# A change to a kernel

A Trainium2 kernel in raw Bass. Each change is traced through the code before it is run; then its result is given, and at the end why.

## The inputs

From the reference program:

~~~python
kernel_name = 'mk_perceiver_d1_seqx_r8_67f90d'
~~~

The reference program's inputs, by name, type and shape:

~~~text
x: float32 [128, 32, 128]
ctx_1024: float32 [128, 257, 128]
fside_SxS2_0: float32 [32, 257]
L0_attn_Wq: float32 [128, 128]
L0_attn_bq: float32 [128]
L0_attn_Wk: float32 [128, 128]
L0_attn_bk: float32 [128]
L0_attn_Wv: float32 [128, 128]
L0_attn_bv: float32 [128]
L0_attn_Wo: float32 [128, 128]
L0_attn_bo: float32 [128]
L0_ffn_gate_w: float32 [128, 8]
L0_ffn_w1: float32 [8, 128, 256]
L0_ffn_b1: float32 [8, 256]
L0_ffn_w2: float32 [8, 256, 128]
L0_ffn_b2: float32 [8, 128]
L0_ffn_ln_g: float32 [8, 128]
L0_ffn_ln_b: float32 [8, 128]
~~~

## The kernel

This version passes the check below. Parts that the changes do not touch are left out, as marked.

~~~python
from contextlib import ExitStack
import concourse.bass as bass
from concourse import mybir
F32 = mybir.dt.float32
I32 = mybir.dt.int32
U32 = mybir.dt.uint32
ALU = mybir.AluOpType
ACT = mybir.ActivationFunctionType
AX = mybir.AxisListType
B, L, D = 128, 32, 128
S = 257
H, DK = 16, 8
NE, F = 8, 256
EPS_LN, EPS_EXPERT = 1e-5, 1e-6
SCALE = float(DK) ** -0.5
P = 128
# ... lines 17 to 19 left out
T = B // TB
# ... lines 21 to 25 left out
def perceiver_layer(nc, x, ctx, fmask, Wq, bq, Wk, bk, Wv, bv, Wo, bo, gate_w, w1, b1, w2, b2, ln_g, ln_b, out, stages=3):
    with ExitStack() as es:
        def sb(name, shape, dt=F32):
            return es.enter_context(nc.sbuf_tensor(name, shape, dt))
# ... lines 30 to 46 left out
        with ExitStack() as s0:
# ... lines 48 to 79 left out
            def _(dve):
# ... lines 81 to 84 left out
                dve.tensor_scalar(own_scaled[:, :, :, :], own_of[:, :, :].unsqueeze(3).to_broadcast([P, 2, HQ, L]), SCALE, None,
                                  ALU.mult).then_inc(dve_set, 1)
                dve.tensor_tensor(hh_of[:, :], own_of[:, 0, :], own_of[:, 1, :], ALU.add).then_inc(dve_set, 1)
                dve.wait_ge(dve_set, 3)
                dve.tensor_scalar(hh_scaled[:, :, :], hh_of[:, :].unsqueeze(2).to_broadcast([P, HQ, L]), SCALE, None,
                                  ALU.mult).then_inc(dve_set, 1)
# ... lines 91 to 97 left out
        with ExitStack() as s1:
# ... lines 99 to 193 left out
            def _(pool):
# ... lines 195 to 197 left out
                def half(t, h, first=False):
# ... lines 199 to 204 left out
                    for u in range(2):
                        i = pool.tensor_tensor(
                            Qbd[:, h, u, :, :].rearrange("p j (q l) -> p j q l", q=HQ),
                            Qt[:, :].rearrange("p (j l) -> p j l", j=HB).unsqueeze(2).to_broadcast([P, HB, HQ, L]),
                            own_scaled[:, u, :, :].unsqueeze(1).to_broadcast([P, HB, HQ, L]), ALU.mult)
# ... lines 210 to 213 left out
                    for j in range(HB):
                        i = pool.tensor_tensor(last_bd[:, h, j, :], last_rep[:, h, :], last_sel[:, j, :], ALU.mult)
# ... lines 216 to 227 left out
            def _(pe):
                def turn_keys(t, j, first=False):
# ... lines 230 to 232 left out
                    if not first:
                        pe.wait_ge(kt_sb, b)
                        if j % HB == 2 and not (isinstance(t, int) and t == 0 and j == 2):
# ... lines 236 to 302 left out
                def lagging(t, s):
                    fresh = isinstance(t, int) and t == 0
# ... lines 305 to 388 left out
            def _(dve):
# ... lines 390 to 400 left out
                def normalise2(t, h, first=False):
# ... lines 402 to 405 left out
                    dve.tensor_scalar(xn[:, :], xh[:, h, :], xmv[:, 0:1], xrs[:, 0:1], ALU.subtract, ALU.mult).then_inc(xn_sb, 1)
# ... lines 407 to 412 left out
                def keep_probs(t, s, first=False):
# ... lines 414 to 417 left out
                    dve.tensor_tensor(Et[:, s % 4, :, :, :].rearrange("p u k c -> p (u k c)"), ETP[s % 2][:, :],
                                      mask_T[:, :, :, :].rearrange("p u k c -> p (u k c)"), ALU.mult).then_inc(et_sb, 1)
                def keep_last(t, h):
                    m = 2 * t + h
                    dve.wait_ge(lastt_ps, m + 1)
                    if not (isinstance(t, int) and t == 0 and h == 0):
                        dve.wait_ge(av_full, m)
                    dve.tensor_tensor(last_Et[:, :], TURN[0:HB * NQ, :], mask_last[:, :], ALU.mult).then_inc(lastt_sb, 1)
# ... lines 426 to 428 left out
                def own_outputs(t, h):
# ... lines 430 to 432 left out
                    if not (isinstance(t, int) and t == 0):
                        if h == 0:
                            dve.wait_ge(o_t, t)
                    for q in range(HQ):
                        r = slice(32 * q, 32 * q + 32)
                        i = dve.tensor_tensor(
                            O_n[r, :, HB * NQ * h:HB * NQ * (h + 1)].rearrange("p d u -> p u d"),
                            AV[r, :, :].rearrange("p j (g c) -> p (j g) c", g=NQ)[:, :, DK * q:DK * q + DK],
                            rden[r, :].unsqueeze(2).to_broadcast([32, HB * NQ, DK]), ALU.mult)
                    i.then_inc(o_n, 1)
                def add_tile(t):
# ... lines 444 to 446 left out
                    xt = X[:, t, :] if isinstance(t, int) else X[:, bass.ds(t, 1), :].rearrange("p a c -> p (a c)")
# ... lines 448 to 493 left out
def attend(nc, es, X, ident, hh_of, hh_scaled, Wq, bq, Wk, bk, Wv, bv, Wo, bo):
    with ExitStack() as s2:
        def sb(name, shape, dt=F32):
            return s2.enter_context(nc.sbuf_tensor(name, shape, dt))
# ... lines 498 to 599 left out
        def tile_of(t):
            return X[:, t, :] if isinstance(t, int) else X[:, bass.ds(t, 1), :].rearrange("p a c -> p (a c)")
# ... lines 602 to 606 left out
        def later(t):
            return not (isinstance(t, int) and t == 0)
        with nc.Block() as block:
            @block.vector
            def _(dve):
# ... lines 612 to 623 left out
                def norm(t):
# ... lines 625 to 628 left out
                    for e in range(2):
                        i = dve.tensor_scalar(xn[:, e, :], xt[:, e * D:(e + 1) * D], mv[:, e, 0:1], rs[:, e:e + 1],
                                              ALU.subtract, ALU.mult)
# ... lines 632 to 650 left out
                def own(t, h):
# ... lines 652 to 655 left out
                    dve.tensor_tensor(Oc[:, :, HB * h:HB * h + HB, :].rearrange("p a b g -> p b a g"),
                                      PE_[h][:, :, :].rearrange("p j (a g) -> p j a g", g=NQ),
                                      hh_wide[:, :, :].rearrange("p q a -> p (q a)").unsqueeze(1).unsqueeze(3).to_broadcast(
                                          [P, HB, HQ * TB, NQ]), ALU.mult).then_inc(o_sb, 1)
# ... lines 660 to 685 left out
            def _(pool):
                def front(t):
# ... lines 688 to 690 left out
                    pool.tensor_tensor(Qbd[:, :, :, :], Qt[:, :, :].unsqueeze(2).to_broadcast([P, TB, HQ, L]),
                                       hh_scaled[:, :, :].unsqueeze(1).to_broadcast([P, TB, HQ, L]), ALU.mult).then_inc(q_bd, 1)
                def normalise(t, h):
# ... lines 694 to 697 left out
                    pool.tensor_tensor(En[:, h, :, :], E[:, h, :, :], sm[:, h, :].unsqueeze(2).to_broadcast([P, HB * NQ, L]),
                                       ALU.mult).then_inc(en_sb, 1)
# ... lines 700 to 823 left out
                                      Kbd[:, b, :, :].rearrange("p g s -> p (g s)"), start=True, stop=True)
                    i.then_inc(s_ps, 1)
                def turn_probs(t, h):
                    m = 2 * t + h
                    pe.wait_ge(en_sb, m + 1)
                    if later(t):
                        pe.wait_ge(o_sb, m - 1)
                    for j in range(HB):
                        i = pe.transpose(PE_[h][:, j, :], En[:, h, NQ * j:NQ * j + NQ, :].rearrange("p g s -> p (g s)"),
                                         ident[:, :])
                    i.then_inc(et_ps, 1)
                def weigh(t, h):
                    m = 2 * t + h
                    pe.wait_ge(et_sb, m + 1)
                    pe.wait_ge(v_bd[h], t + 1)
                    for j in range(HB):
                        i = pe.matmul(PE_[h][:, j, :], Vbd[:, HB * h + j, :], Et[:, h, j, :], start=True, stop=True)
                    i.then_inc(o_ps, 1)
                def project_out(t):
                    pe.wait_ge(o_sb, 2 * t + 2)
                    if later(t):
                        pe.wait_ge(x2, t)
                    for e in range(2):
                        for q in range(HQ):
                            a = TB * q + HQ * e
                            i = pe.matmul(PY[:, e * D:(e + 1) * D], Oc[:, a:a + HQ, :, :].rearrange("p a b g -> p (a b g)"),
                                          W["o"][:, :], start=(q == 0), stop=(q == HQ - 1))
                    i.then_inc(y_ps, 1)
                def body(t, more):
                    scores(t, 0)
                    scores(t, 1)
                    if more:
                        turn(t + 1)
                        project(t + 1)
                        values(t + 1, 0)
                        values(t + 1, 1)
                    turn_probs(t, 0)
                    weigh(t, 0)
                    turn_probs(t, 1)
                    weigh(t, 1)
                    project_out(t)
                turn(0)
                project(0)
                values(0, 0)
                values(0, 1)
                run(body, pe)
def mix_experts(nc, es, X, ident, gate_w, w1, b1, w2, b2, ln_g, ln_b, out):
    with ExitStack() as s3:
        def sb(name, shape, dt=F32):
            return s3.enter_context(nc.sbuf_tensor(name, shape, dt))
        def ps(name, shape):
            return s3.enter_context(nc.psum_tensor(name, shape, F32))
        def sem(name):
            return s3.enter_context(nc.semaphore(name))
        FH = F // P
        NP = NE // 2
        G = sb("G3", [P, NE])
        W1 = sb("W13", [P, NE, F])
        W2 = sb("W23", [P, NE, FH, D])
        b1_rows = sb("b1_rows", [NE * FH, P])
        b1c = sb("b1c", [P, NE * FH])
        b2r = sb("b2r", [P, NE, D])
        gr = sb("gr", [P, NE, D])
        b_rows = sb("b_rows", [NE, D])
        iota_i = sb("iota_i", [P, NE], I32)
        iota_f = sb("iota_f", [P, NE])
        neg_half = sb("neg_half3", [P, 8])
        stat = sb("stat3", [P, 2, 6])
        mv = sb("mv3", [P, 2, 2])
        var = sb("var3", [P, 2])
        rs = sb("rs3", [P, 2])
        xn = sb("xn3", [P, 2, D])
        xT = sb("xT3", [P, 2 * P])
        XB = sb("XB", [P, NE, 2, D])
        gs = sb("gs", [P, 2, NE])
        top = sb("top", [P, 2, 8])
        top_i = sb("top_i", [P, 2, 8], U32)
        top_f = sb("top_f", [P, 2, 2])
        gap = sb("gap", [P, 2])
        th = sb("th", [P, 2])
# ... lines 904 to 909 stand in the diff
        zstat = sb("zstat", [P, NP, 4, 6])
        zm = sb("zm", [P, 2, 8])
        zd = sb("zd", [P, 2, 8])
        zv = sb("zv", [P, 2, 8])
        zr = sb("zr", [P, 2, 8])
        zs = sb("zs", [P, 2, 8])
        zb = sb("zb", [P, 2, 8])
        Y = sb("Y", [P, 2, 4, D])
        U = sb("U", [P, 2, 4, D])
        acc = sb("acc", [P, 4, D])
        res = sb("res", [P, 2, D])
        Xo = sb("Xo", [P, 2 * D])
        PH = [ps(f"PH{i}", [P, FH, 2 * P]) for i in range(2)]
        PO = [ps(f"PO{i}", [P, 4, D]) for i in range(2)]
        PA = ps("PA3", [P, 512])
        PW = ps("PW3", [P, 512])
        PB = ps("PB3", [P, 2 * D])
        w_in, set_pool, set_pe, set_dve = sem("w_in3"), sem("set_pool3"), sem("set_pe3"), sem("set_dve3")
        n_stat, n_mv, n_var, n_rs, n_xn = sem("n_stat3"), sem("n_mv3"), sem("n_var3"), sem("n_rs3"), sem("n_xn3")
        xt_ps, xt_sb, xb_sb = sem("xt_ps3"), sem("xt_sb3"), sem("xb_sb3")
        g_ps, g_sb, t_max, t_idx, t_gap, t_th, t_pr, t_hot, w_sb = (sem(n) for n in (
            "g_ps", "g_sb", "t_max", "t_idx", "t_gap", "t_th", "t_pr", "t_hot", "w_sb"))
        wt_ps, wt_sb, b_ps = sem("wt_ps3"), sem("wt_sb3"), sem("b_ps3")
        h_ps, h_sb, o_ps = sem("h_ps3"), sem("h_sb3"), sem("o_ps3")
        z_sb, z_st, z_m, z_v, z_r, z_s, z_b, y_sb, u_sb, acc_sb = (sem(n) for n in (
            "z_sb", "z_st", "z_m", "z_v", "z_r", "z_s", "z_b", "y_sb3", "u_sb3", "acc_sb"))
        x_b, r1, x3 = sem("x_b"), sem("r1"), sem("x3")
        stored = sem("stored")
        def tile_of(t):
            return X[:, t, :] if isinstance(t, int) else X[:, bass.ds(t, 1), :].rearrange("p a c -> p (a c)")
        def later(t):
            return not (isinstance(t, int) and t == 0)
        def run(slots, eng):
            slots(0)
            slots(1)
            with eng.Fori(2, T - 1) as t:
                slots(t)
            slots(T - 1)
        block = s3.enter_context(nc.Block())
        @block.sync
        def _(sp):
            sp.dma_start(W1[:, :, :], w1.rearrange("e c f -> c e f")).then_inc(w_in, 16)
            sp.dma_start(G[:, :], gate_w).then_inc(w_in, 16)
            sp.dma_start(b1_rows[:, :], b1.rearrange("e (a f) -> (e a) f", a=FH)).then_inc(w_in, 16)
            for a in range(FH):
                sp.dma_start(W2[:, :, a, :], w2[:, a * P:(a + 1) * P, :].rearrange("e f d -> f e d")).then_inc(w_in, 16)
            sp.dma_start(b2r[:, :, :].rearrange("p e d -> p (e d)"),
                         b2.rearrange("e d -> (e d)").unsqueeze(0).to_broadcast([P, NE * D])).then_inc(w_in, 16)
            sp.dma_start(gr[:, :, :].rearrange("p e d -> p (e d)"),
                         ln_g.rearrange("e d -> (e d)").unsqueeze(0).to_broadcast([P, NE * D])).then_inc(w_in, 16)
            sp.dma_start(b_rows[:, :], ln_b).then_inc(w_in, 16)
            def keep(t):
                sp.wait_ge(x3, t + 1)
                for q in range(HQ):
                    sp.dma_start(out[bass.ds(TB * t, TB), :, :].rearrange("b (g q e) c -> q b g (e c)", g=NQ, q=HQ)[q],
                                 Xo[32 * q:32 * q + 32, :]).then_inc(stored, 16)
            keep(0)
            with sp.Fori(1, T) as t:
                keep(t)
            sp.wait_ge(stored, 16 * HQ * T)
        @block.gpsimd
        def _(pool):
            pool.iota(iota_i[:, :], pattern=[[1, NE]], base=0, channel_multiplier=0).then_inc(set_pool, 1)
            pool.memset(neg_half[:, :], -0.5).then_inc(set_pool, 1)
            pool.wait_ge(w_in, 16 * 8)
            pool.wait_ge(set_pool, 2)
            def power(t):
                pool.wait_ge(n_var, t + 1)
                if later(t):
                    pool.wait_ge(n_xn, t)
                pool.tensor_tensor(rs[:, :], var[:, :], neg_half[:, 0:2], ALU.pow).then_inc(n_rs, 1)
            def spread(t, p):
                pool.wait_ge(n_xn, t + 1)
                if later(t):
                    pool.wait_ge(z_sb, NP * (t - 1) + p + 1)
                pool.tensor_tensor(XB[:, 2 * p:2 * p + 2, :, :], xn[:, :, :].unsqueeze(1).to_broadcast([P, 2, 2, D]),
                                   b2r[:, 2 * p:2 * p + 2, :].unsqueeze(2).to_broadcast([P, 2, 2, D]), ALU.add).then_inc(xb_sb, 1)
            def inverse(t, q):
                pool.wait_ge(z_v, 2 * t + q + 1)
                pool.tensor_tensor(zr[:, q, :], zv[:, q, :], neg_half[:, :], ALU.pow).then_inc(z_r, 1)
            def gather(t, p):
                pool.wait_ge(u_sb, NP * t + p + 1)
                if p == 1:
                    pool.tensor_tensor(acc[:, :, :], U[:, 0, :, :], U[:, 1, :, :], ALU.add).then_inc(acc_sb, 1)
                else:
                    pool.wait_ge(acc_sb, (NP - 1) * t + p - 1)
                    pool.tensor_tensor(acc[:, :, :], acc[:, :, :], U[:, p % 2, :, :], ALU.add).then_inc(acc_sb, 1)
            def finish(t):
                pool.wait_ge(acc_sb, (NP - 1) * t + NP - 1)
                pool.tensor_tensor(res[:, :, :], acc[:, 0:2, :], acc[:, 2:4, :], ALU.add).then_inc(r1, 1)
                pool.wait_ge(x_b, t + 1)
                pool.wait_ge(r1, t + 1)
                if later(t):
                    pool.wait_ge(stored, 16 * HQ * t)
                pool.tensor_tensor(Xo[:, :], res[:, :, :].rearrange("p e d -> p (e d)"), tile_of(t), ALU.add).then_inc(x3, 1)
# ... lines 1005 to 1012 stand in the diff
                inverse(t, 0)
                if later(t):
# ... lines 1015 to 1031 stand in the diff
        @block.tensor
        def _(pe):
            def turn(t):
                pe.wait_ge(n_xn, t + 1)
                if later(t):
                    pe.wait_ge(g_sb, t)
                for e in range(2):
                    i = pe.transpose(PA[:, e * P:(e + 1) * P], xn[:, e, :], ident[:, :])
                i.then_inc(xt_ps, 1)
            def gates(t):
                for e in range(2):
                    i = pe.matmul(PA[:, 256 + NE * e:256 + NE * e + NE], xT[:, e * P:(e + 1) * P], G[:, :], start=True, stop=True)
                i.then_inc(g_ps, 1)
            def turn_weights(t):
                pe.wait_ge(w_sb, t + 1)
                if later(t):
                    pe.wait_ge(wt_sb, t)
                for e in range(2):
                    i = pe.transpose(PW[0:NE, e * P:(e + 1) * P], wt[:, e, :], ident[:, :])
                i.then_inc(wt_ps, 1)
            def mix_bias(t):
                pe.wait_ge(wt_sb, t + 1)
                if later(t):
                    pe.wait_ge(x_b, t)
                for e in range(2):
                    i = pe.matmul(PB[:, e * D:(e + 1) * D], wT[:, e * P:(e + 1) * P], b_rows[:, :], start=True, stop=True)
                i.then_inc(b_ps, 1)
            def first(t, x):
                n = NE * t + x
                if x == 0:
                    pe.wait_ge(xt_sb, t + 1)
                if not (isinstance(t, int) and t == 0 and x < 2):
                    pe.wait_ge(h_sb, n - 1)
                for a in range(FH):
                    i = pe.matmul(PH[x % 2][:, a, :], W1[:, x, a * P:(a + 1) * P], xT[:, :], start=True, stop=True)
                i.then_inc(h_ps, 1)
            def second(t, x):
                n = NE * t + x
                pe.wait_ge(h_sb, n + 1)
                p = x // 2
                if x % 2 == 0 and not (isinstance(t, int) and t == 0 and p < 2):
                    pe.wait_ge(z_sb, NP * t + p - 1)
                for e in range(2):
                    for a in range(FH):
                        i = pe.matmul(PO[p % 2][:, 2 * (x % 2) + e, :], hid[:, x % 2, a, e * P:(e + 1) * P], W2[:, x, a, :],
                                      start=(a == 0), stop=(a == FH - 1))
                i.then_inc(o_ps, 1)
            def slots(t):
                last = isinstance(t, int) and t == T - 1
                for x in range(NE):
                    first(t, x)
                    if x == 0:
                        gates(t)
                    if x == NE - 1 and not last:
                        turn(t + 1)
                    if x > 0:
# ... lines 1088 to 1096 stand in the diff
            pe.wait_ge(set_dve, 1)
            turn(0)
            run(slots, pe)
            second(T - 1, NE - 1)
        @block.scalar
        def _(act):
            def turned(t):
                act.wait_ge(xt_ps, t + 1)
                if later(t):
                    act.wait_ge(h_ps, NE * t)
                    act.wait_ge(g_ps, t)
                act.activation(xT[:, :], PA[:, 0:256], ACT.Copy).then_inc(xt_sb, 1)
            def gelu(t, x):
                n = NE * t + x
                act.wait_ge(h_ps, n + 1)
                if not (isinstance(t, int) and t == 0 and x < 2):
                    act.wait_ge(o_ps, n - 1)
                for a in range(FH):
                    i = act.activation(hid[:, x % 2, a, :], PH[x % 2][:, a, :], ACT.Gelu, bias=b1c[:, FH * x + a:FH * x + a + 1])
                i.then_inc(h_sb, 1)
            def half_tangent(t):
                act.wait_ge(t_gap, t + 1)
                if later(t):
                    act.wait_ge(t_pr, t)
                act.activation(th[:, :], gap[:, :], ACT.Tanh, scale=0.5).then_inc(t_th, 1)
            def weights(t):
                act.wait_ge(wt_ps, t + 1)
                if later(t):
                    act.wait_ge(b_ps, t)
                act.activation(wT[:, :], PW[0:NE, 0:2 * P], ACT.Copy).then_inc(wt_sb, 1)
            def scaled(t, p, x):
                n = NP * t + p
                if x == 0:
                    act.wait_ge(z_b, 2 * t + p // 2 + 1)
                    if not (isinstance(t, int) and t == 0 and p < 2):
                        act.wait_ge(u_sb, n - 1)
                for k in range(2 * x, 2 * x + 2):
                    f = 4 * (p % 2) + k
                    i = act.activation(Y[:, p % 2, k, :], Z[:, p, k, :], ACT.Identity, scale=zs[:, p // 2, f:f + 1],
                                       bias=zb[:, p // 2, f:f + 1])
                if x == 1:
                    i.then_inc(y_sb, 1)
            def slots(t):
                last = isinstance(t, int) and t == T - 1
                for x in range(NE):
# ... lines 1142 to 1155 stand in the diff
            for x in range(NE - 1):
                scaled(T - 1, (x + 1) // 2, (x + 1) % 2)
        @block.vector
        def _(dve):
            def norm_stats(t):
                xt = tile_of(t)
                for e in range(2):
                    i = dve.bn_stats(stat[:, e, :], xt[:, e * D:(e + 1) * D])
                i.then_inc(n_stat, 1)
            def norm_mean(t):
                dve.wait_ge(n_stat, t + 1)
                dve.nop(nofuse=True)
                for e in range(2):
                    i = dve.bn_aggr(mv[:, e, :], stat[:, e, :])
                i.then_inc(n_mv, 1)
            def norm_var(t):
                dve.wait_ge(n_mv, t + 1)
                dve.tensor_scalar(var[:, :], mv[:, :, 1], EPS_LN, None, ALU.add).then_inc(n_var, 1)
            def norm(t):
                dve.wait_ge(n_rs, t + 1)
                if later(t):
                    dve.wait_ge(xt_ps, t)
                    dve.wait_ge(xb_sb, NP * t)
                xt = tile_of(t)
                for e in range(2):
                    i = dve.tensor_scalar(xn[:, e, :], xt[:, e * D:(e + 1) * D], mv[:, e, 0:1], rs[:, e:e + 1],
                                          ALU.subtract, ALU.mult)
                i.then_inc(n_xn, 1)
            def keep_gates(t):
                dve.wait_ge(g_ps, t + 1)
                dve.tensor_copy(gs[:, :, :], PA[:, 256:256 + 2 * NE].rearrange("p (e x) -> p e x", e=2)).then_inc(g_sb, 1)
            def choose(t):
                dve.wait_ge(g_sb, t + 1)
                dve.nop(nofuse=True)
                for e in range(2):
                    i = dve.max(top[:, e, :], gs[:, e, :])
                i.then_inc(t_max, 1)
            def places(t):
                dve.wait_ge(t_max, t + 1)
                dve.tensor_tensor(gap[:, :], top[:, :, 0], top[:, :, 1], ALU.subtract).then_inc(t_gap, 1)
                for e in range(2):
                    i = dve.max_index(top_i[:, e, :], top[:, e, :], gs[:, e, :])
                i.then_inc(t_idx, 1)
            def one_hot(t):
                dve.wait_ge(t_idx, 3 * t + 1)
                dve.tensor_copy(top_f[:, :, :], top_i[:, :, 0:2]).then_inc(t_idx, 1)
            def one_hot2(t):
                dve.wait_ge(t_idx, 3 * t + 2)
                dve.tensor_tensor(hot[:, :, :, :], iota_f[:, :].unsqueeze(1).unsqueeze(1).to_broadcast([P, 2, 2, NE]),
                                  top_f[:, :, :].unsqueeze(3).to_broadcast([P, 2, 2, NE]), ALU.is_equal).then_inc(t_idx, 1)
            def shares(t):
                dve.wait_ge(t_th, t + 1)
                dve.tensor_scalar(pr[:, :, 0], th[:, :], 0.5, 0.5, ALU.mult, ALU.add)
                dve.tensor_scalar(pr[:, :, 1], th[:, :], -0.5, 0.5, ALU.mult, ALU.add).then_inc(t_pr, 1)
            def weigh(t):
                dve.wait_ge(t_pr, t + 1)
                dve.wait_ge(t_idx, 3 * t + 3)
                dve.tensor_tensor(hot[:, :, :, :], hot[:, :, :, :], pr[:, :, :].unsqueeze(3).to_broadcast([P, 2, 2, NE]),
                                  ALU.mult).then_inc(t_hot, 1)
            def weigh2(t):
# ... lines 1216 to 1221 stand in the diff
                dve.wait_ge(o_ps, NE * t + 2 * p + 2)
                dve.wait_ge(xb_sb, n + 1)
                if later(t):
                    dve.wait_ge(y_sb, NP * (t - 1) + p + 1)
                dve.tensor_tensor(Z[:, p, :, :], PO[p % 2][:, :, :], XB[:, 2 * p:2 * p + 2, :, :].rearrange("p x e d -> p (x e) d"),
                                  ALU.add).then_inc(z_sb, 1)
            def stats(t, p):
                n = NP * t + p
                dve.wait_ge(z_sb, n + 1)
                for i4 in range(4):
                    i = dve.bn_stats(zstat[:, p, i4, :], Z[:, p, i4, :])
                i.then_inc(z_st, 1)
            def spans(q):
                return [zstat[:, 2 * q:2 * q + 2, :, j] for j in (1, 2, 4, 5)]
            def wide(a, q):
                return a[:, q, :].rearrange("p (a b) -> p a b", a=2)
            def variance(t, q):
                m = 2 * t + q
                me, ve, mo, vo = spans(q)
                dve.wait_ge(z_st, NP * t + 2 * q + 2)
                dve.tensor_tensor(wide(zd, q), me, mo, ALU.subtract)
                dve.tensor_tensor(wide(zv, q), ve, vo, ALU.add)
                dve.tensor_tensor(wide(zm, q), me, mo, ALU.add).then_inc(z_m, 1)
                dve.wait_ge(z_m, 2 * m + 1)
                dve.tensor_tensor(zd[:, q, :], zd[:, q, :], zd[:, q, :], ALU.mult)
                dve.tensor_scalar(zv[:, q, :], zv[:, q, :], 1.0 / D, EPS_EXPERT, ALU.mult, ALU.add).then_inc(z_m, 1)
            def variance2(t, q):
                m = 2 * t + q
                dve.wait_ge(z_m, 2 * m + 2)
                dve.scalar_tensor_tensor(zv[:, q, :], zd[:, q, :], 0.25, zv[:, q, :], ALU.mult, ALU.add).then_inc(z_v, 1)
# ... lines 1252 to 1262 stand in the diff
                dve.scalar_tensor_tensor(zb[:, q, :], zm[:, q, :], -0.5, zs[:, q, :], ALU.mult, ALU.mult).then_inc(z_b, 1)
            def gained(t, p):
                n = NP * t + p
                k = p % 2
                dve.wait_ge(y_sb, n + 1)
                if p >= 2:
                    dve.wait_ge(acc_sb, (NP - 1) * t + p - 1)
                elif later(t):
                    dve.wait_ge(acc_sb, (NP - 1) * (t - 1) + 2 + p)
                dve.tensor_tensor(U[:, k, :, :].rearrange("p (x e) d -> p x e d", x=2),
                                  Y[:, k, :, :].rearrange("p (x e) d -> p x e d", x=2),
                                  gr[:, 2 * p:2 * p + 2, :].unsqueeze(2).to_broadcast([P, 2, 2, D]), ALU.mult).then_inc(u_sb, 1)
            def biased(t):
                dve.wait_ge(b_ps, t + 1)
# ... lines 1277 to 1291 stand in the diff
                one_hot(t)
                collect(t, 0)
# ... lines 1294 to 1321 stand in the diff
                factors(t, 0)
                if later(t):
                    gained(t - 1, 3)
                factors2(t, 0)
            dve.wait_ge(set_pool, 2)
            dve.tensor_copy(iota_f[:, :], iota_i[:, :])
            dve.wait_ge(set_pe, 1)
            dve.tensor_copy(b1c[:, :], PW[:, 0:NE * FH]).then_inc(set_dve, 1)
            norm_stats(0)
            norm_mean(0)
            norm_var(0)
            norm(0)
            run(slots, dve)
            collect(T - 1, 3)
            stats(T - 1, 3)
            gained(T - 1, 0)
# ... lines 1338 to 1343 stand in the diff
            gained(T - 1, 3)
def store(nc, es, X, out):
    done = es.enter_context(nc.semaphore("stored_dbg"))
    block = es.enter_context(nc.Block())
    @block.sync
    def _(sp):
        for q in range(HQ):
            for b in range(TB):
                sp.dma_start(out.rearrange("(t b) (g q e) c -> q b g t (e c)", t=T, g=NQ, q=HQ)[q, b],
                             X[32 * q + NQ * b:32 * q + NQ * b + NQ, :, :]).then_inc(done, 16)
        sp.wait_ge(done, 16 * HQ * TB)
_INS = ["x", "ctx_1024", "fside_SxS2_0"] + ["L0_attn_" + n for n in ("Wq", "bq", "Wk", "bk", "Wv", "bv", "Wo", "bo")] + [
    "L0_ffn_" + n for n in ("gate_w", "w1", "b1", "w2", "b2", "ln_g", "ln_b")]
def kernel(**inputs):
    import numpy as _np
    import concourse.bacc as _bacc
    from concourse import mybir as _mybir
    from concourse.bass_utils import run_bass_kernel_spmd as _run
    nc = _bacc.Bacc("TRN2", target_bir_lowering=False, num_devices=1)
    arrays, args = {}, []
    for name in _INS:
        a = _np.ascontiguousarray(inputs[name])
        arrays[f"in_{name}_dram"] = a
        args.append(nc.dram_tensor(f"in_{name}_dram", a.shape, _mybir.dt.from_np(a.dtype), kind="ExternalInput").ap())
    args.append(nc.dram_tensor("out_0_dram", (B, L, D), F32, kind="ExternalOutput").ap())
    perceiver_layer(nc, *args)
    r = _run(nc, [arrays], core_ids=[0])
    return r.results[0]["out_0_dram"]
~~~

## The check

Each version is built for the chip and then run in the instruction-level simulator with its race detector on. The run must end, and the outputs must be finite and agree with the reference within bounds. A version can fail by a data race, a semaphore race, a deadlock, NaN or inf, wrong values, a read of memory that it has not written, or a refusal by the build. The simulator fills memory that was never written with NaN and refuses most reads of bytes that still belong to an earlier tile.

## Change 1, to the kernel above

~~~diff
--- before.py
+++ after.py
@@ -904,6 +904,7 @@
         pr = sb("pr", [P, 2, 2])
         hot = sb("hot", [P, 2, 2, NE])
         wt = sb("wt", [P, 2, NE])
+        w_kept = sb("w_kept", [P, 2, NE // 2])
         wT = sb("wT", [NE, 2 * P])
         hid = sb("hid", [P, 2, FH, 2 * P])
         Z = sb("Z", [P, NP, 4, D])
@@ -1005,8 +1006,11 @@
             def slots(t):
                 last = isinstance(t, int) and t == T - 1
                 if later(t):
+                    inverse(t - 1, 1)
+                    spread(t, 2)
+                    if not (isinstance(t, int) and t == 1):
+                        finish(t - 2)
                     spread(t, 3)
-                    inverse(t - 1, 1)
                     gather(t - 1, 1)
                 if not last:
                     power(t + 1)
@@ -1015,17 +1019,16 @@
                     gather(t - 1, 2)
                 if not last:
                     spread(t + 1, 0)
+                if later(t):
+                    gather(t - 1, 3)
+                if not last:
                     spread(t + 1, 1)
-                if later(t):
-                    gather(t - 1, 3)
-                    finish(t - 1)
-                if not last:
-                    spread(t + 1, 2)
             power(0)
             for p in range(NP):
                 spread(0, p)
             run(slots, pool)
             inverse(T - 1, 1)
+            finish(T - 2)
             for p in range(1, NP):
                 gather(T - 1, p)
             finish(T - 1)
@@ -1088,9 +1091,9 @@
                         second(t, x - 1)
                     elif later(t):
                         second(t - 1, NE - 1)
-                    if x == 3:
+                    if x == 4:
                         turn_weights(t)
-                    if x == 4:
+                    if x == 5:
                         mix_bias(t)
             pe.wait_ge(w_in, 16 * 8)
             pe.transpose(PW[:, 0:NE * FH], b1_rows[:, :], ident[0:NE * FH, 0:NE * FH]).then_inc(set_pe, 1)
@@ -1142,14 +1145,14 @@
                     gelu(t, x)
                     if x == NE - 1 and not last:
                         turned(t + 1)
-                    if x == 1:
-                        half_tangent(t)
-                    if x == 3:
+                    if x == 4:
                         weights(t)
                     if x == NE - 1:
                         scaled(t, 0, 0)
                     elif later(t):
                         scaled(t - 1, (x + 1) // 2, (x + 1) % 2)
+                    if x == 1:
+                        half_tangent(t)
             act.wait_ge(set_dve, 1)
             turned(0)
             run(slots, act)
@@ -1216,6 +1219,7 @@
                 dve.wait_ge(t_hot, t + 1)
                 if later(t):
                     dve.wait_ge(wt_ps, t)
+                dve.tensor_copy(w_kept[:, :, :], wt[:, :, NE // 2:NE])
                 dve.tensor_tensor(wt[:, :, :], hot[:, :, 0, :], hot[:, :, 1, :], ALU.add).then_inc(w_sb, 1)
             def collect(t, p):
                 n = NP * t + p
@@ -1252,11 +1256,11 @@
             def factors(t, q):
                 m = 2 * t + q
                 dve.wait_ge(z_r, m + 1)
-                dve.wait_ge(w_sb, t + 1)
+                dve.wait_ge(w_sb, t + 1 + q)
                 if later(t):
                     dve.wait_ge(y_sb, NP * (t - 1) + 2 * q + 2)
                 dve.tensor_tensor(zs[:, q, :].rearrange("p (x e) -> p e x", x=4), zr[:, q, :].rearrange("p (x e) -> p e x", x=4),
-                                  wt[:, :, 4 * q:4 * q + 4], ALU.mult).then_inc(z_s, 1)
+                                  (wt[:, :, 0:NE // 2] if q == 0 else w_kept[:, :, :]), ALU.mult).then_inc(z_s, 1)
             def factors2(t, q):
                 m = 2 * t + q
                 dve.wait_ge(z_s, m + 1)
@@ -1277,15 +1281,15 @@
                 dve.tensor_tensor(tile_of(t), tile_of(t), PB[:, :], ALU.add).then_inc(x_b, 1)
             def slots(t):
                 last = isinstance(t, int) and t == T - 1
+                keep_gates(t)
                 if later(t):
                     collect(t - 1, 3)
-                keep_gates(t)
+                choose(t)
                 if later(t):
                     stats(t - 1, 3)
-                choose(t)
+                places(t)
                 if later(t):
                     variance(t - 1, 1)
-                places(t)
                 if later(t):
                     variance2(t - 1, 1)
                     gained(t - 1, 0)
@@ -1294,28 +1298,27 @@
                 one_hot2(t)
                 stats(t, 0)
                 shares(t)
-                if later(t):
-                    factors(t - 1, 1)
                 weigh(t)
-                if later(t):
-                    factors2(t - 1, 1)
-                weigh2(t)
                 if not last:
                     norm_stats(t + 1)
-                if later(t):
+                weigh2(t)
+                if later(t):
+                    factors(t - 1, 1)
+                if not last:
+                    norm_mean(t + 1)
+                if later(t):
+                    factors2(t - 1, 1)
                     gained(t - 1, 1)
                 if not last:
-                    norm_mean(t + 1)
+                    norm_var(t + 1)
                 collect(t, 1)
-                if not last:
-                    norm_var(t + 1)
                 stats(t, 1)
                 if later(t):
                     gained(t - 1, 2)
                 variance(t, 0)
-                biased(t)
                 variance2(t, 0)
                 collect(t, 2)
+                biased(t)
                 if not last:
                     norm(t + 1)
                 stats(t, 2)
@@ -1338,6 +1341,8 @@
             variance(T - 1, 1)
             variance2(T - 1, 1)
             gained(T - 1, 1)
+            dve.wait_ge(w_sb, T)
+            dve.tensor_copy(w_kept[:, :, :], wt[:, :, NE // 2:NE]).then_inc(w_sb, 1)
             factors(T - 1, 1)
             factors2(T - 1, 1)
             gained(T - 1, 2)
~~~

### Trace

**1. Hunks, in order.**
- A new SBUF tensor `w_kept` [P, 2, 4] is added, 32 bytes per partition.
- Pool `slots`: `inverse(t - 1, 1)` and `spread(t, 2)` open the slot. `finish(t - 2)` replaces `finish(t - 1)`. `gather(t - 1, 3)` moves ahead of `spread(t + 1, 1)`, and `finish(T - 2)` follows the loop. Buffers: XB, zr, acc, res, Xo.
- PE: `turn_weights` moves to x == 4 and `mix_bias` to x == 5 (PW, PB).
- ACT: `weights` moves to x == 4, and `half_tangent` follows `scaled`.
- `weigh2`: copies `wt[:, :, 4:8]` into `w_kept` before wt is rewritten.
- `factors`: waits w_sb at `t + 1 + q`; q = 1 reads `w_kept`.
- DVE `slots`: reordered.
- DVE tail: a wait for w_sb T, a copy with an increment, then `factors(T - 1, 1)`.

**2. Pool order.** After the change, slot t runs inverse(t-1,1), spread(t,2), finish(t-2), spread(t,3), gather(t-1,1), power(t+1), inverse(t,0), gather(t-1,2), spread(t+1,0), gather(t-1,3), spread(t+1,1). The prologue does spread(0,0..3). Slot 0 does spread(1,0) and spread(1,1); slot 1 does spread(1,2) and spread(1,3). The xb_sb increments therefore stay in p order.

Is XB overwritten too early? `spread(t, 2)` waits for z_sb 4(t-1)+3, which is `collect(t-1, 2)`, the reader of that part. This closes.

**3. finish and acc.** Slot 2 runs finish(0), a middle slot t runs finish(t-2), slot T-1 runs finish(T-3), and the tail runs finish(T-2) and finish(T-1). Each tile is finished once. Does gather(t-1,1) destroy acc before finish(t-2) has read it? finish waits `pool.wait_ge(r1, t + 1)` after its read, so the read is complete before the next gather is issued. At symbolic t = 2 the stored wait is for 0, which holds. x_b for t-2 came two slots earlier.

**4. U slots.** gained(t-1,2) waits for acc_sb 3(t-1)+1, from gather(t-1,1). That gather needs gained(t-1,1), which stands earlier on DVE, and finish(t-2), whose stores depend only on earlier tiles. gained(t-1,1) needs acc_sb 3(t-2)+3, from gather(t-2,3) in the previous slot. No cycle here.

**5. DVE against ACT and PE, a middle slot.** keep_gates needs gates(t), issued at PE x = 0 ahead of second(t-1,7), so putting it before collect(t-1,3) is harmless. Does half_tangent after scaled(t-1,1,0) stall? That scaled waits for z_b 2(t-1)+1 and u_sb 4(t-1), both from slot t-1.

scaled(t-1,2,0) at ACT x = 3 waits for z_b 2(t-1)+2, now set after weigh2(t). weigh2 needs half_tangent(t) at x = 1, and collect(t,0) before it needs second(t,1) at PE x = 2, which needs only gelu(t,1). ACT x = 3 can therefore proceed.

turn_weights at PE x = 4 follows second(t,3) and needs weigh2. ACT weights follows gelu(t,4), whose first(t,4) is already issued. mix_bias at x = 5 needs that weights. DVE reaches biased after collect(t,2), which needs second(t,5) at PE x = 6, after mix_bias. No engine waits on its own later work.

**6. norm(t+1).** It waits for n_rs t+2 and xb_sb 4(t+1). power(t+1) follows gather(t-1,1), whose gained(t-1,1) stands before norm_var. spread(t,3) needs only collect(t-1,3). PE turn(t+1) is at x = 7, and second(t,5) precedes it. The chain moves.

**7. Values of factors.** For q = 0 in slot t, wt holds tile t. For q = 1, factors(t-1,1) now runs after weigh2(t), and the preceding copy took tile t-1's experts 4..7. The wait value is (t-1)+1+1 = t+1, met by weigh2(t). The copy has no increment, but the add that increments follows it; the Trainium skill's vector page says the next op does not start until the pipe empties, unless it is not held, and that this is not a data-visibility fence. Is visibility safe here? The reader waits on the later add's completion, on an engine whose queue is strict FIFO, so w_kept has been written by then. In the tail, w_sb goes T to T+1 by the copy itself, and factors waits for T+1. PE asks at most for T, so no other wait is confused.

**8. The copy's source on ordinary trips.** For t = 1, `dve.wait_ge(wt_ps, t)` stands first; wt_ps 1 comes from turn_weights(0), which waited for w_sb 1. Tile 0's wt is therefore complete. The next add writes wt after the copy has begun reading the same bytes in order on the same engine; the read leads the write. w_kept's previous reader, factors(t-2,1), is closed by factors2's z_s wait.

**9. The copy's source on the first trip.** `slots(0)` calls weigh2(0). Only the wt_ps wait sits under `if later(t)`; `dve.tensor_copy(w_kept[:, :, :], wt[:, :, NE // 2:NE])` is unguarded. Who has written wt? Its only write is the add on the next line. The pool prelude writes iota_i and neg_half. The DVE prelude writes iota_f, b1c and the norm buffers. No memset names wt.

The copy at t = 0 therefore reads 16 of wt's columns (2 × 4 in each partition's upper half, 8 floats) before any write: NaN, or what an earlier stage's released tensor left there.

**10. A correction and the consequence.** "16 of wt's columns" in step 9 is wrong: it is 8 floats per partition. Does the value reach an output? factors(-1,1) is not run at t = 0, and weigh2(1) overwrites w_kept before factors(0,1) reads it. The result would be right. The fault is the read itself, which the check counts. Whether wt's bytes were used by the attention stage depends on allocations left out, so whether they hold NaN or stale finite data cannot be told.

**11. Remaining operands.** w_kept as [P, 2, 4] matches the [P, 2, 4] views of zs and zr, with SBUF inputs from partition 0. 32 bytes is small growth.

**12. Weighing.** The reordering holds no cycle and no unordered access that could be found. One fault is certain on every schedule: weigh2(0) reads wt before its first write. It cannot alter the numbers, so a pass remains possible if stale bytes from an earlier stage go unnoticed. The forecast is a refusal of that read.

Verdict before the run: it reads memory that it has not written, or goes out of bounds (chance of passing: 32 in 100).

### Result

The version read memory that it had not written, or went out of bounds.

~~~text
RuntimeError: Attempt to read data for sbuf tensor wt (id: 101) accessed memory that's potentially conflicting with
  - Et2 (line 497, 
~~~

## Trying a fix

Step 9 found this: the message's sbuf tensor `wt` (id 101) is read by the copy into `w_kept` in `weigh2(0)`. `Et2` and the cut-off line number 497 belong to an earlier tensor's allocation, likely the bytes' last holder. Tile 0 needs no saved weights.

~~~diff
--- before.py
+++ after.py
@@ -1220,5 +1220,5 @@
                 if later(t):
                     dve.wait_ge(wt_ps, t)
-                dve.tensor_copy(w_kept[:, :, :], wt[:, :, NE // 2:NE])
+                    dve.tensor_copy(w_kept[:, :, :], wt[:, :, NE // 2:NE])
                 dve.tensor_tensor(wt[:, :, :], hot[:, :, 0, :], hot[:, :, 1, :], ALU.add).then_inc(w_sb, 1)
             def collect(t, p):
~~~

The copy now runs only from tile 1 on, after `w_sb` has marked the previous add complete, and `factors(0, 1)` still finds tile 0's weights, saved in `weigh2(1)`. No semaphore count changes, since this copy has no increment. The tail copy follows a wait for `w_sb` T. The remaining risk is a second fault in the reordered slots, or an objection to the copy's read directly before the add's write. Neither shows in the printed order, so a pass is likely. Chance of passing: 84 in 100.

The patched version failed with a data race.

~~~text
RaceCondition: Single-core race (core 0)
WRITE(wt) without proper synchronization with prior op READ(wt) which is DVE instruction #1287, but this WRITE is only synchronized with DVE instructions through #1284.
Prior Instruction I-4067 : DVE TensorCopy wait:S[wt_ps3]>=1 out=[dt.float32@w_kept_set:[[8, 128], [1, 8]]] in=[dt.float32@wt_set+4:[[16, 128], [8, 2], [1, 4]]] 
Current Instruction I-4068 : DVE TensorTensor out=[dt.float32@wt_set:[[16, 128], [1, 16]]] in=[dt.float32@hot_set:[[32, 128], [16, 2], [1, 8]], dt.float32@hot_set+8:[[32, 128], [16, 2], [1, 8]]] op=AluOpType.add  update:S[w_sb]++1
~~~

### A second try, on top of the first

The first cause held: the unwritten read is gone, and a fault it hid now shows. In `weigh2(1)` the copy I-4067, DVE instruction #1287, waits for `wt_ps3` at 1 and reads `wt` from column 4. I-4068, the add, then writes all of `wt`. It is synchronized with DVE only through #1284, so the read is not covered. Step 8 let engine order close this write after read; the check wants a completion wait. The change set it off by placing the copy before the add without an increment. The repair here is to signal the copy and make the add wait. Reusing `w_sb` would shift the counts PE waits for, so a separate semaphore serves: one increment per tile from 1, hence value t. The tail copy has no later write of `wt`.

~~~diff
--- before.py
+++ after.py
@@ -936,4 +936,5 @@
             "z_sb", "z_st", "z_m", "z_v", "z_r", "z_s", "z_b", "y_sb3", "u_sb3", "acc_sb"))
         x_b, r1, x3 = sem("x_b"), sem("r1"), sem("x3")
+        w_saved = sem("w_saved3")
         stored = sem("stored")
         def tile_of(t):
@@ -1220,5 +1221,6 @@
                 if later(t):
                     dve.wait_ge(wt_ps, t)
-                    dve.tensor_copy(w_kept[:, :, :], wt[:, :, NE // 2:NE])
+                    dve.tensor_copy(w_kept[:, :, :], wt[:, :, NE // 2:NE]).then_inc(w_saved, 1)
+                    dve.wait_ge(w_saved, t)
                 dve.tensor_tensor(wt[:, :, :], hot[:, :, 0, :], hot[:, :, 1, :], ALU.add).then_inc(w_sb, 1)
             def collect(t, p):
~~~

Copy t raises `w_saved` to t, and the add waits for exactly that, so the read of `wt` and the write of `w_kept` are complete first. The wait follows its own increment on one engine, so it adds no cycle. Its count starts at tile 1 and never meets PE's `w_sb` waits. The cost is one more semaphore. Earlier readers of `hot`, `zs` and `w_kept` are closed by waits. A third fault in the reordered slots remains possible. Chance of passing: 86 in 100.

The patched version passed the check.

The patched version passed, so both faults that the runs showed are closed; it was not run on a chip. The add now waits for the copy's completion. Placing the guarded copy before the operations in `shares` would let the existing `t_pr` wait cover it; that is untested. In the first try, "Tile 0 needs no saved weights" is false: `weigh2(1)` saves them for `factors(0, 1)`; slot 0 has none to save. "Neither shows in the printed order" is also false: the copy stood directly before the add.

## Why change 1 failed

Two rules decide the case, both from the check. Most reads of bytes that still belong to an earlier tensor, this copy's among them, are refused, whether or not the value is used. Before the change `factors` was the reader of `wt` on DVE, and it ran only after `weigh2(0)` had written it.

The second rule: a write over bytes that an earlier DVE instruction read needs a wait or an explicit drain that covers that read's completion; standing later in the same queue is not enough for the race detector. Before the change `factors2(t - 1, 1)`, with its wait for `z_s`, stood between the read of `wt` in `factors(t - 1, 1)` and the add in `weigh2(t)`. The new copy had no wait between itself and the add.

For the first fault a chip would not be harmed, by the code: the slot-0 garbage in `w_kept` has no reader, since `factors(t - 1, 1)` starts in slot 1, after that slot's copy has overwritten it. For the second fault, the runs show only that the race detector asks for the wait; they do not show that a chip would let the add overwrite bytes that the copy has yet to read. Not run on a chip.

The trace in hindsight. The forecast was right, and step 9 decided it. The runs then showed a second fault that the trace missed. Step 8 rests the add's write after the copy's read on engine order ("the read leads the write"), which the race detector does not accept, so step 12's "no unordered access that could be found" does not hold under the check. False: step 9, "16 of wt's columns": 2 × 4 = 8 floats per partition, as step 10 corrects; they are elements 4 to 7 and 12 to 15 of the row, so "each partition's upper half" is wrong too. Step 12, "a pass remains possible if stale bytes from an earlier stage go unnoticed": the check refuses the copy's read of such bytes. Step 6, "spread(t,3) needs only collect(t-1,3)": it also waits `pool.wait_ge(n_xn, t + 1)` and stands behind `finish(t - 2)`; n_xn t+1 came from norm(t) in the previous slot, so the conclusion holds. On step 10's doubt about left-out allocations, the first message names `Et2` as an earlier holder of bytes that the copy read; the message is cut off there. Step 7 rests the visibility of `w_kept` on queue order; the patched version waits for the copy's own increment on every trip that copies, so its pass does not test that argument.

To carry over. When a change adds a copy that saves a buffer's old value before its rewrite, check the first trip: a guard over the wait alone leaves the copy reading a buffer that nothing has written, even where its result is never used. Then check that a wait or an explicit drain between the copy and the rewrite covers the copy's read, also on one engine.
